# A change to a kernel

A Trainium2 kernel in raw Bass. Each change is traced through the code before it is run; then its result is given, and at the end why.

## The inputs

From the reference program:

~~~python
kernel_name = 'mk_xattn_seq_d4_seqx_r8_4e1169'
~~~

The reference program's inputs, by name, type and shape:

~~~text
x: float32 [2, 256, 128]
ctx_1024: float32 [2, 512, 128]
itok_BxS2_4_31999: int32 [2, 512]
ctxb_2048x64: float32 [2, 512, 64]
mask_BxS2_bf1: bool [2, 512]
L0_xattn_qkv_w: float32 [384, 128]
L0_xattn_qkv_b: float32 [384]
L0_xattn_self_out_w: float32 [128, 128]
L0_xattn_self_out_b: float32 [128]
L0_xattn_q_w: float32 [128, 128]
L0_xattn_q_b: float32 [128]
L0_xattn_kv_w: float32 [256, 128]
L0_xattn_kv_b: float32 [256]
L0_xattn_cross_out_w: float32 [128, 128]
L0_xattn_cross_out_b: float32 [128]
L0_xattn_w12: float32 [1024, 128]
L0_xattn_b12: float32 [1024]
L0_xattn_w3: float32 [128, 512]
L0_xattn_b3: float32 [128]
L0_xattn_ln1_g: float32 [128]
L0_xattn_ln1_b: float32 [128]
L0_xattn_ln2_g: float32 [128]
L0_xattn_ln2_b: float32 [128]
L0_xattn_ln3_g: float32 [128]
L0_xattn_ln3_b: float32 [128]
L1_xattn_A: float32 [64, 64]
L1_xattn_Bmat: float32 [128, 64]
L1_xattn_Cmat: float32 [64, 128]
L1_xattn_W_in: float32 [128, 128]
L1_xattn_b_in: float32 [128]
L1_xattn_W_qkv: float32 [384, 128]
L1_xattn_b_qkv: float32 [384]
L1_xattn_W_o: float32 [128, 128]
L1_xattn_b_o: float32 [128]
L1_xattn_W_prog: float32 [128, 64]
L1_xattn_b_prog: float32 [128]
L1_xattn_g1: float32 [128]
L1_xattn_beta1: float32 [128]
L1_xattn_g2: float32 [128]
L1_xattn_beta2: float32 [128]
L2_xattn_sa_wq: float32 [128, 128]
L2_xattn_sa_bq: float32 [128]
L2_xattn_sa_wk: float32 [128, 128]
L2_xattn_sa_bk: float32 [128]
L2_xattn_sa_wv: float32 [128, 128]
L2_xattn_sa_bv: float32 [128]
L2_xattn_sa_g: float32 [128]
L2_xattn_sa_b: float32 [128]
L2_xattn_ca_wq: float32 [128, 128]
L2_xattn_ca_bq: float32 [128]
L2_xattn_ca_wk: float32 [128, 128]
L2_xattn_ca_bk: float32 [128]
L2_xattn_ca_wv: float32 [128, 128]
L2_xattn_ca_bv: float32 [128]
L2_xattn_ca_g: float32 [128]
L2_xattn_ca_b: float32 [128]
L2_xattn_ffn_w1: float32 [128, 128]
L2_xattn_ffn_b1: float32 [128]
L2_xattn_ffn_w2: float32 [128, 128]
L2_xattn_ffn_b2: float32 [128]
L2_xattn_ffn_g: float32 [128]
L2_xattn_ffn_b: float32 [128]
L3_xattn_Wq: float32 [128, 128]
L3_xattn_Wk: float32 [128, 128]
L3_xattn_Wv: float32 [128, 128]
L3_xattn_Wo: float32 [128, 128]
L3_xattn_g_q: float32 [128]
L3_xattn_g_c: float32 [128]
L3_xattn_g_out: float32 [128]
~~~

## The kernel

This version passes the check below. Parts that the changes do not touch are left out, as marked.

~~~python
from contextlib import ExitStack
import numpy as np
import concourse.bass as bass
from concourse import mybir
ALU = mybir.AluOpType
ACT = mybir.ActivationFunctionType
AX_X = mybir.AxisListType.X
F32 = mybir.dt.float32
BF16 = mybir.dt.bfloat16
U8 = mybir.dt.uint8
B, T, D = 2, 256, 128
S2 = 512
QT = T // 128
S_STATE, P_PROG, F_FF = 64, 64, 512
BIG = 1e30
PARTS = 3
TERM_ROWS = 96
MASK_ROW = 48
TERMS = 6
Q_TERM = [0, 0, 0, 1, 1, 2]
K_TERM = [0, 1, 2, 0, 1, 0]
HEADS = [16, 16, 8, 16, 16, 16]
KEYS = [T, S2, S2, T, S2, S2]
SA0, CA0, CA1, SA2, CA2, CA3 = range(6)
SCALE = [8 ** -0.5, 8 ** -0.5, 0.25, 1.0 / 16.0, 1.0, 8 ** -0.5]
UNITS = [(layer, b) for layer in range(6) for b in range(B)]
W_COLS = {}
# ... lines 28 to 35 left out
W_TOTAL = _at
W_FIRST = W_COLS["o0"][0]
W_NEXT = W_COLS["w12"][0]
ONES_AT = (0, 1, 2, 3, 4, 10)
COLS = ["bq0", "bk0", "bq1", "bk1", "bq2", "bk2", "bq3", "bk3", "bq4", "bk4", "g_ln1", "b_ln1", "g_ln2", "b_ln2",
        "g_x1", "b_x1", "g_x2", "b_x2", "b_in", "g_sa", "b_sa", "g_ca", "b_ca", "b_f1", "g_q", "g_c"] + \
       [f"b12_{i}" for i in range(8)]
COL = {n: i for i, n in enumerate(COLS)}
ROWS = ["bv0", "bo0", "bv1", "bo1", "b3", "bv2", "bo2", "bprog", "bv3", "bv4", "bf2"]
ROW = {n: i for i, n in enumerate(ROWS)}
TOKS = ["g_ln1", "b_ln1", "g_ln2", "b_ln2", "g_ln3", "b_ln3", "g_sa", "b_sa", "g_ca", "b_ca", "g_ffn", "b_ffn", "g_out"]
TOK = {n: i for i, n in enumerate(TOKS)}
def bf16_parts(x):
    parts = []
    x = np.float32(x)
    for _ in range(PARTS):
        p = np.float32((np.array(x, np.float32).view(np.uint32) & np.uint32(0xFFFF0000)).view(np.float32))
        if p != 0:
            parts.append(float(p))
        x = np.float32(x - p)
    return parts
SLOPES = (2.0 ** (-8.0 * np.arange(1, 17, dtype=np.float32) / 16)).astype(np.float32)
SLOPE_PARTS = [(h, p) for h in range(16) for p in bf16_parts(SLOPES[h])]
SLOPE_OF = [[n for n, (hh, _) in enumerate(SLOPE_PARTS) if hh == h] for h in range(16)]
ROOT2 = float(np.sqrt(np.float32(2.0)))
POWERS = [SLOPE_OF[h][0] for h in range(1, 16, 2)]
assert all(len(SLOPE_OF[h]) == 1 for h in range(1, 16, 2)) and all(b - a == POWERS[1] - POWERS[0] for a, b in zip(POWERS, POWERS[1:]))
GROUPS = [(u, g) for u, (layer, _) in enumerate(UNITS) for g in range(HEADS[layer] // 4)]
GROUP_AT = {ug: gi for gi, ug in enumerate(GROUPS)}
STEPS = [(gi, kt) for gi, (u, _) in enumerate(GROUPS) for kt in range(KEYS[UNITS[u][0]] // 128)]
STEP_AT = {s: n for n, s in enumerate(STEPS)}
RING = 3
WARM_UP = (14, 3, 2, 1)
FIRST_BURST = 10
IN_SCAN = [("maskprep",), ("mod1",), ("mod2",), ("flag",), ("pre", 0), ("preT", 0), ("pre", 1), ("preT", 1)] + \
          [x for u in (8, 9) for x in (("kproj", u), ("ksplit", u), ("kload", u), ("vproj", u))] + \
          [("cnorm", 10), ("cT", 10), ("kproj", 10), ("ksplit", 10), ("kload", 10), ("vproj", 10),
           ("cnorm", 11), ("cT", 11), ("kproj", 11), ("ksplit", 11), ("vproj", 11)]
PIECES = {"mod1": 2, "mod2": 2, "flag": 1, "pre": 2, "preT": 2, "kproj": 4, "vproj": 4, "cT": 4}
PIECE_AT = {6 + 4 * n: x for n, x in enumerate((item, i) for item in IN_SCAN for i in range(PIECES.get(item[0], 0)))}
assert max(PIECE_AT) < T - 8
def heads_of(gi):
    u, g = GROUPS[gi]
    if UNITS[u][0] == SA0:
        first = 8 * (g % 2) + g // 2
        return list(range(first, first + 8, 2))
    return list(range(4 * g, 4 * g + 4))
def slots(gi):
    h = heads_of(gi)
    return slice(h[0], h[3] + 1, h[1] - h[0])
def exp_scale(gi):
    return ROOT2 if UNITS[GROUPS[gi][0]][0] == SA0 and heads_of(gi)[0] % 2 == 0 else 1.0
def last_step(u):
    return max(n for n, (gi, _) in enumerate(STEPS) if GROUPS[gi][0] == u) + 1
def tiles(gi):
    n = S2 // KEYS[UNITS[GROUPS[gi][0]][0]]
    return [(qt, j, n) for qt in range(QT) for j in range(0, 4, n)]
def chain(u):
    layer = UNITS[u][0]
# ... lines 95 to 111 left out
def layer_of(item):
    return UNITS[item[1]][0]
def parts(item):
    kind, layer = item[0], UNITS[GROUPS[item[1]][0]][0] if item[0] in ("scores", "shift", "finish") else None
    if kind == "scores":
        last = item[2] == len(tiles(item[1])) - 1
# ... lines 118 to 146 left out
def needs():
    n = {}
    def line(items, *first):
        before = list(first)
        for item in items:
            n.setdefault(item, []).extend(before)
            before = [item]
    last_group = lambda u: GROUP_AT[(u, HEADS[UNITS[u][0]] // 4 - 1)]
    last_values = lambda u: ("values", last_step(u) - 1)
    for gi, (u, g) in enumerate(GROUPS):
        layer, b = UNITS[u]
# ... lines 158 to 160 left out
        for kt in range(KEYS[layer] // 128):
# ... lines 162 to 168 left out
        gi, kt = STEPS[s]
# ... lines 170 to 175 left out
    for u, (layer, b) in enumerate(UNITS):
# ... lines 177 to 194 left out
    for item, what in ((("kload", 0), "k0"), (("qload", 1), "q1"), (("kload", 1), "k1"), (("kload", 4), "late")):
# ... lines 196 to 207 left out
        line([("vproj", u)], ("vclear", u))
    for b in range(B):
        line([("kload", 2 + b)], ("kclear", b))
    order = [0, 1, 2, 3, 4, 5, 6, 7]
    source = {6: [("xT", 0)], 7: [("xT", 1)], 4: [("cT", 4)], 5: [("cT", 5)]}
    for i, u in enumerate(order):
        line([("kproj", u), *([] if UNITS[u][0] in (SA0, SA2) else [("krest", u)]), ("ksplit", u), ("kload", u)], *source.get(u, []), *([("ksplit", order[i - 1])] if i else []))
        line([("vproj", u)], *source.get(u, []))
    line([("kload", 5)], last_values(0))
    line([("kload", 11)], ("scan",), last_values(7))
    contexts = [4, 5]
    line([("ctxstats",)], ("kproj", 1))
    for i, u in enumerate(contexts):
        line([("cnorm", u), ("cT", u)], ("ctxstats",))
        if i:
            line([("cnorm", u)], ("cT", contexts[i - 1]))
            line([("cT", u)], ("kproj", contexts[i - 1]), ("vproj", contexts[i - 1]))
    for f in range(4):
        line([("glu", 3, f)], ("ffout", 2))
    line([("relu", 9)], ("ffout", 8))
    line([("win", 4)], ("ffout", 3))
    line([("win", 5)], ("uproj", 4))
    line([("oproj", 5), ("warm", 0), ("nT", 5, "a"), ("warm", 1), ("win", 5), ("warm", 2), ("uproj", 5), ("warm", 3), ("scan",)])
    line([("scan",)], ("uproj", 4), ("uproj", 5), ("finish", last_group(5)), ("vproj", 5), ("kload", 5), last_values(1))
    for b in range(B):
        line([("xT", b), ("qproj", 2 * SA2 + b), ("qsplit", 2 * SA2 + b), ("qload", 2 * SA2 + b)], ("scan",))
        line([("ssm", b)], ("xT", b), ("shift", GROUP_AT[(6, 0)]))
# ... lines 235 to 237 left out
    for kind in ("qproj", "kproj", "vproj"):
        line([(kind, 7)], ("shift", GROUP_AT[(6, 0)]))
    return n
def last_values_of(gi):
    return ("values", STEP_AT[(gi, KEYS[UNITS[GROUPS[gi][0]][0]] // 128 - 1)])
IN_RING = {"scores", "shift", "finish", "attnT", "oproj", "nT", "qproj", "kproj", "vproj", "glu", "ffout", "relu",
           "win", "uproj", "ssm", "xT", "cT", "mod1", "mod2", "flag", "pre", "preT"}
FIRST = {"inputs": 3.0, "step": 0.03, "values": -0.6, "shift": 1.24, "finish": 0.5, "drain": 0.5, "triangle": -0.6, "scores": 0.0}
CHAIN_FIRST, EXTRA_FIRST = 0.51, -0.45
AHEAD = 3
IDLE = 0.3
LEAD = 4
HOP = 0.25
def schedule():
    need = needs()
    done, free, ring, uses, out = {}, {}, [0.0] * RING, 0, []
    extra = {k for k in need if k[0] in ("kproj", "krest", "ksplit", "kload", "vproj", "cnorm", "cT", "ctxstats")
             and (len(k) == 1 or UNITS[k[1]][0] not in (SA0, SA2))}
    left = dict(need)
    at_group = 0
# ... lines 258 to 260 left out
        for item, before in left.items():
# ... lines 262 to 300 left out
        _, item, marks, t = best
        kind = item[0]
        for engine, end in marks:
            free[engine] = end
        if kind in IN_RING:
# ... lines 306 to 328 left out
SCHED = schedule()
BANK = {}
# ... lines 331 to 337 left out
IN_CHAIN = {"stats", "pow", "norm", "tokd", "zadd", "outmul"}
CHAIN = {}
# ... lines 340 to 345 left out
SIDE = {}
# ... lines 347 to 352 left out
KSPLITS = [i[1] for i in SCHED if i[0] == "ksplit"]
KRESTS = [i[1] for i in SCHED if i[0] == "krest"]
CNORMS = [i[1] for i in SCHED if i[0] == "cnorm"]
NORM_COLS = {(SA0, "a"): ("g_ln1", "b_ln1"), (CA0, "a"): ("g_ln2", "b_ln2"), (CA0, "c"): ("g_x1", "b_x1"),
             (CA1, "a"): ("g_x2", "b_x2"), (SA2, "a"): ("g_sa", "b_sa"), (CA2, "a"): ("g_ca", "b_ca"),
             (CA2, "c"): ("g_q", None)}
NORM_TOKS = {(SA0, "a"): ("g_ln1", "b_ln1"), (CA0, "a"): ("g_ln2", "b_ln2"), (CA0, "b"): ("g_ln3", "b_ln3"),
             (SA2, "a"): ("g_sa", "b_sa"), (CA2, "a"): ("g_ca", "b_ca"), (CA2, "b"): ("g_ffn", "b_ffn")}
RMS = {(CA2, "c"), (CA3, "a")}
FROM_X = {(CA0, "c"), (CA1, "a"), (CA2, "c")}
EPS = {True: 1e-6, False: 1e-5}
def build_program(nc, x_tok, x_t, ctx_tok, ctx_t, probs, mask, w, cols, rows, toks, ident, dist, slopes, tri, ones, out):
    with ExitStack() as stack:
        def sb(name, shape, dt=F32):
            return stack.enter_context(nc.sbuf_tensor(name, shape, dt))
        def sem(name):
            return stack.enter_context(nc.semaphore(name))
        w_sb = sb("w_sb", [128, W_TOTAL])
        col_sb = sb("col_sb", [128, len(COLS)])
        row_sb = sb("row_sb", [1, len(ROWS), 128])
        tok_sb = sb("tok_sb", [128, len(TOKS), 128])
        id_sb = sb("id_sb", [128, 128])
# ... lines 375 to 377 left out
        ones_row = sb("ones_row", [1, 128])
        inv_col = sb("inv_col", [128, 1])
# ... lines 380 to 382 left out
        probs_sb = sb("probs_sb", [128, B, 4, P_PROG])
        mask_sb = sb("mask_sb", [1, B, S2], U8)
        flag_row = sb("flag_row", [1, B])
        flag = sb("flag", [128, B])
        pmean = sb("pmean", [P_PROG, B])
        modrow = sb("modrow", [1, B, 128])
# ... lines 389 to 403 left out
        X = [sb(f"X{b}", [128, QT, D]) for b in range(B)]
# ... lines 405 to 407 left out
        XT = [sb(f"XT{b}", [128, T]) for b in range(B)]
# ... lines 409 to 415 left out
        kf = sb("kf", [128, S2])
        kp = [sb(f"kp{i}", [128, PARTS, S2], BF16) for i in range(2)]
# ... lines 418 to 428 left out
        cn = sb("cn", [128, 4, 128])
        cT = sb("cT", [128, S2])
        hT = sb("hT", [128, 4, T])
        mrow = w_sb[0:1, 0:B * S2 // 2].bitcast(BF16).rearrange("p (b t) -> p b t", b=B)
        UT = w_sb[0:S_STATE, 1024:1024 + T * B].rearrange("p (t b) -> p t b", b=B)
        G = w_sb[0:S_STATE, 1536:1536 + T * B].rearrange("p (t b) -> p t b", b=B)
        kp_self = [w_sb[:, at:at + PARTS * T // 2].bitcast(BF16).rearrange("p (n t) -> p n t", n=PARTS) for at in (W_COLS["q1"][0], W_COLS["w3"][0])]
        spare = sb("spare", [128, 1])
        ring = [stack.enter_context(nc.psum_tensor(f"ring{k}", [128, 512], F32)) for k in range(RING)]
        st_ps = [stack.enter_context(nc.psum_tensor(f"st_ps{i}", [128, 1024], F32)) for i in range(2)]
        o_ps = stack.enter_context(nc.psum_tensor("o_ps", [128, 512], F32))
        scan_ps = st_ps[0][0:S_STATE, 0:512]
        z_dram = {u: nc.dram_tensor(f"z_scratch{u}", (16, T, 8), F32).ap() for u in range(12) if UNITS[u][0] in (SA2, CA2)}
# ... lines 442 to 453 left out
        late_cleared = sem("late_cleared")
# ... lines 455 to 468 left out
        keys_split = sem("keys_split")
# ... lines 470 to 474 left out
        values_done = sem("values_done")
# ... lines 476 to 479 left out
        cn_done = sem("cn_done")
        mask_done = sem("mask_done")
# ... lines 482 to 486 left out
        def W(name, k=128):
            at, n = W_COLS[name]
            return w_sb[0:k, at:at + n]
        def C(name):
            return col_sb[:, COL[name]:COL[name] + 1]
        def v_pack(u):
            layer, b = UNITS[u]
            t = (v_self if layer in (SA0, SA2) else v_even if layer in (CA0, CA2) else v_odd)[b]
            return t[:, :].rearrange("p (t h c) -> p t h c", h=HEADS[layer], c=16 if HEADS[layer] == 16 else 32)
        def k_rows(u, first, end):
            layer, b = UNITS[u]
            if layer in (SA0, SA2):
                return k_odd[1][first:end, b * 16 * T:(b + 1) * 16 * T]
            return (k_odd if layer in (CA1, CA3) else k_even)[b][first:end, :]
        def q_rows(u, first, end):
            return q_pack[UNITS[u][1]][first:end, :]
        def head_dim(u):
            return D // HEADS[UNITS[u][0]]
        def q_term(u, n):
            return q_pack[UNITS[u][1]][n:TERMS * head_dim(u):TERMS, :]
        def k_term(u, n):
            layer, b = UNITS[u]
            end = TERMS * head_dim(u)
            if layer in (SA0, SA2):
                return k_odd[1][n:end:TERMS, b * 16 * T:(b + 1) * 16 * T]
            return (k_odd if layer in (CA1, CA3) else k_even)[b][n:end:TERMS, :]
        def claim(e, key):
            k, n = BANK[key]
            if n:
                e.wait_ge(bank_free[k], n)
            return ring[k]
        def filled(e, key):
            k, n = BANK[key]
            e.wait_ge(bank_full[k], n + 1)
            return ring[k]
        def taken(e, key):
            k, n = BANK[key]
            e.wait_ge(bank_free[k], n + 1)
        def full(key):
            return bank_full[BANK[key][0]]
        def free(key):
            return bank_free[BANK[key][0]]
        def key_parts(u):
            return kp_self[UNITS[u][1]] if UNITS[u][0] == SA2 else kp[KSPLITS.index(u) % 2]
        def landings(u):
            return 16 * (TERMS + (u in ONES_AT) + (UNITS[u][0] == CA3))
        def keys_free(e, i):
            if i >= 2 and UNITS[KSPLITS[i]][0] != SA2:
                e.wait_ge(k_landed[KSPLITS[i - 2]], landings(KSPLITS[i - 2]))
        def loaded(e, layer):
            if layer == SA0:
                e.wait_ge(in_first, 64)
            elif layer == CA0:
                e.wait_ge(in_next, 64)
            else:
                e.wait_ge(in_rest, 80)
        def chained(e, key):
            e.wait_ge(chain_s[UNITS[key[1]][1]], CHAIN[key])
        def source_ready(e, u):
            layer, b = UNITS[u]
            if layer == SA0:
                e.wait_ge(in_first, 64)
            elif layer == SA2:
                taken(e, ("xT", b))
            else:
                taken(e, ("nT", u - 2, {CA0: "a", CA1: "c", CA2: "a", CA3: "c"}[layer]))
        def query_source(u):
            layer, b = UNITS[u]
            return xT_in[:, b, :] if layer == SA0 else XT[b][:, :]
        def key_source(e, u):
            layer, b = UNITS[u]
            if layer in (SA0, SA2):
                source_ready(e, u)
                return query_source(u)
            if layer in (CA0, CA2):
                e.wait_ge(in_ctx, 16)
                return ctxT_sb[:, b, :]
            taken(e, ("cT", u))
            return cT[:, :]
# ... lines 566 to 665 left out
        def _(pe):
            pe.wait_ge(consts_set, 2)
            def bias_rows(dst, name, n):
                for i in range(n):
                    pe.matmul(dst[:, i * 128:(i + 1) * 128], ones_row[:, :], row_sb[:, ROW[name], :], start=(i == 0), stop=False, skip_group_check=True)
            def turn(key, src):
                dst = claim(pe, key)
                for qt in range(QT):
                    last = nc.tensor.transpose(dst[:, qt * 128:(qt + 1) * 128], src[:, qt, :], id_sb[:, :])
                last.then_inc(full(key), 1)
# ... lines 676 to 694 left out
            def shift(gi):
                dst = claim(pe, ("shift", gi))
                pe.wait_ge(shift_ready, gi + 1)
                for qt in range(QT):
                    last = nc.tensor.transpose(dst[0:8, qt * 64:(qt + 1) * 64].bitcast(BF16),
                                               shift_p[gi % 2][:, qt, :, :].rearrange("p a h -> p (a h)"), idb_sb[:, :])
                last.then_inc(full(("shift", gi)), 1)
# ... lines 702 to 719 left out
            def values(n):
# ... lines 721 to 747 left out
                else:
                    for j in range(4):
                        last = nc.tensor.matmul(o_ps[32 * j:32 * j + wide, 0:T], v[:, kt, heads_of(gi)[j], :], e[:, j * T:(j + 1) * T],
                                                start=(kt == 0), stop=(kt == last_kt), skip_group_check=True)
                last.then_inc(values_done, 1)
            def keep_clock(n):
                for _ in range(n):
                    nc.tensor.matmul(st_ps[1][:, 0:512], idb_sb[:, :], dist_sb[:, :, :].rearrange("p t k -> p (t k)"), start=True, stop=True)
            def piece(key, i):
                kind, last = key[0], None
                dst = claim(pe, key) if i == 0 else ring[BANK[key][0]]
                if kind == "mod1":
                    for kt in range(4):
                        last = nc.tensor.matmul(dst[0:P_PROG, i:i + 1], probs_sb[:, i, kt, :], inv_col[:, :], start=(kt == 0), stop=(kt == 3))
                elif kind == "mod2":
                    if i == 0:
                        taken(pe, ("mod1",))
                    to = dst[0:1, i * 128:(i + 1) * 128]
                    nc.tensor.matmul(to, ones_row[:, 0:1], row_sb[:, ROW["bprog"], :], start=True, stop=False)
                    last = nc.tensor.matmul(to, pmean[:, i:i + 1], W("prog", P_PROG), start=False, stop=True)
                elif kind == "flag":
                    pe.wait_ge(mask_done, 2)
                    last = nc.tensor.matmul(dst[:, 0:B], ones_row[:, :], flag_row[:, :], start=True, stop=True)
                elif kind == "pre":
                    b = key[1]
                    taken(pe, ("mod2",))
                    to = dst[:, i * 128:(i + 1) * 128]
                    nc.tensor.matmul(to, ones_row[:, :], modrow[:, b, :], start=True, stop=False)
                    last = nc.tensor.matmul(to, UT[:, i * 128:(i + 1) * 128, b], W("cmat", S_STATE), start=False, stop=True)
                elif kind == "preT":
                    taken(pe, ("pre", key[1]))
                    last = nc.tensor.transpose(dst[:, i * 128:(i + 1) * 128], X[key[1]][:, i, :], id_sb[:, :])
                elif kind == "cT":
                    pe.wait_ge(cn_done, CNORMS.index(key[1]) + 1)
                    last = nc.tensor.transpose(dst[:, i * 128:(i + 1) * 128], cn[:, i, :], id_sb[:, :])
                elif kind == "kproj":
                    layer, src = UNITS[key[1]][0], key_source(pe, key[1])
                    last = nc.tensor.matmul(dst[:, i * 128:(i + 1) * 128], W(f"k{layer}"), src[:, i * 128:(i + 1) * 128], start=True, stop=True)
                elif kind == "vproj":
                    layer, src = UNITS[key[1]][0], key_source(pe, key[1])
                    to = dst[:, i * 128:(i + 1) * 128]
                    if layer != CA3:
                        nc.tensor.matmul(to, ones_row[:, :], row_sb[:, ROW[f"bv{layer}"], :], start=True, stop=False)
                    last = nc.tensor.matmul(to, src[:, i * 128:(i + 1) * 128], W(f"v{layer}"), start=(layer == CA3), stop=True)
                if i == PIECES[kind] - 1:
                    last.then_inc(full(key), 1)
            def scan():
                for b in range(B):
                    taken(pe, ("uproj", 2 * CA1 + b))
                pe.wait_ge(exp_done, last_step(2 * CA1 + 1))
                nc.tensor.matmul(scan_ps, W("at", S_STATE), UT[:, :, :].rearrange("p t b -> p (t b)"),
                                 start=True, stop=False, skip_group_check=True).then_inc(scan_pre, 1)
                keep_clock(FIRST_BURST)
                for t in range(2, T):
                    pe.wait_ge(scan_g, t - 1)
                    nc.tensor.matmul(scan_ps[:, (t - 1) * B:t * B], W("at", S_STATE), G[:, t - 1, :], start=False,
                                     stop=(t == T - 1), skip_group_check=True).then_inc(scan_h, 1)
                    if t in PIECE_AT:
                        piece(*PIECE_AT[t])
                    keep_clock(1)
            for item in SCHED:
                kind = item[0]
                if item in IN_SCAN:
# ... lines 811 to 909 left out
                elif kind == "win":
                    u = item[1]
                    taken(pe, ("nT", u, "a"))
                    dst = claim(pe, item)
                    nc.tensor.matmul(dst[:, 0:T], W("win"), XT[UNITS[u][1]][:, :], start=True, stop=True).then_inc(full(item), 1)
                elif kind == "uproj":
                    u = item[1]
                    taken(pe, ("win", u))
                    dst = claim(pe, item)
                    nc.tensor.matmul(dst[0:S_STATE, 0:T], W("bmat"), hT[:, 0, :], start=True, stop=True).then_inc(full(item), 1)
                elif kind == "warm":
                    pe.wait_ge(exp_done, last_step(2 * CA1 + 1))
                    keep_clock(WARM_UP[item[1]])
                elif kind == "scan":
                    scan()
                elif kind == "ssm":
                    b = item[1]
                    dst = claim(pe, item)
                    for qt in range(QT):
                        last = nc.tensor.matmul(dst[:, qt * 128:(qt + 1) * 128], G[:, qt * 128:(qt + 1) * 128, b], W("cmat", S_STATE), start=True, stop=True)
                    last.then_inc(full(item), 1)
        @block.scalar
        def _(act):
            act.dma_start(id_sb[:, :], ident).then_inc(in_ident, 16)
            act.dma_start(row_sb[:, :, :], rows).then_inc(in_first, 16)
            act.dma_start(dist_sb[:, :, :], dist).then_inc(in_const, 16)
            act.dma_start(slope_sb, slopes[:, POWERS[0]:POWERS[-1] + 1:POWERS[1] - POWERS[0], :]).then_inc(in_const, 16)
            act.wait_ge(in_first, 64)
            nc.scalar.activation(half_b[:, :], col_sb[:, COL["b12_0"]:COL["b12_0"] + 4], ACT.Copy, scale=0.5).then_inc(half_set, 1)
            for item in SCHED:
                kind = item[0]
                if item in IN_SCAN:
                    continue
                if kind == "step":
                    n = item[1]
                    act.wait_ge(st_full, n + 1)
                    if n >= 3:
                        act.wait_ge(values_done, n - 2)
                    nc.scalar.activation(probs_e[n % 3][:, :], st_ps[n % 2][:, :], ACT.Exp, scale=exp_scale(STEPS[n][0])).then_inc(exp_done, 1)
                elif kind == "drain":
                    gi = item[1]
# ... lines 951 to 1006 left out
                elif item == ("kload", 0):
                    act.wait_ge(cleared["k0"], 1)
                    act.dma_start(k_rows(0, TERM_ROWS, TERM_ROWS + 2), ones[:, 0:16 * T]).then_inc(k_landed[0], 16)
                    for part in range(PARTS):
                        if part < 2:
                            act.wait_ge(k_parts[0], part + 1)
                        else:
                            act.wait_ge(keys_split, KSPLITS.index(0) + 1)
                        for n in range(TERMS):
                            if K_TERM[n] == part:
                                act.dma_start(k_term(0, n).rearrange("p (h t) -> p h t", t=T), kp[KSPLITS.index(0) % 2][:, part, 0:T]).then_inc(k_landed[0], 16)
                elif kind == "krest":
                    u = item[1]
                    n, i = KEYS[UNITS[u][0]], KSPLITS.index(u)
                    act.wait_ge(keys_rest, KRESTS.index(u) + 1)
                    nc.scalar.activation(kp[i % 2][:, 1, 0:n], kf[:, 0:n], ACT.Copy).then_inc(keys_second, 1)
                elif kind == "vproj":
                    u = item[1]
                    layer, b = UNITS[u]
                    hd, nkt = head_dim(u), KEYS[layer] // 128
                    src = filled(act, item)
                    if u < 6:
                        act.wait_ge(values_cleared, u + 1)
                    if layer == SA2:
                        act.wait_ge(values_done, last_step(2 * SA0 + b))
                    nc.scalar.activation(v_pack(u)[:, :, :, 0:hd], src[:, 0:nkt * 128].rearrange("p (t h d) -> p t h d", t=nkt, d=hd),
                                         ACT.Copy).then_inc(free(item), 1)
                elif kind == "glu":
                    u, f = item[1], item[2]
                    b = UNITS[u][1]
# ... lines 1037 to 1039 left out
                    act.wait_ge(half_set, 1)
                    nc.scalar.activation(glu_t[b][f % 2][:, :], src[:, 0:T], ACT.Tanh, scale=0.5, bias=half_b[:, f:f + 1]).then_inc(gate_done, 1)
                elif kind == "relu":
                    src = filled(act, item)
                    nc.scalar.activation(hT[:, 0, :], src[:, 0:T], ACT.Relu, bias=C("b_f1")).then_inc(free(item), 1)
                elif item == ("warm", 0):
                    nc.scalar.activation(spare[:, :], col_sb[:, 0:1], ACT.Silu)
                elif kind == "win":
                    src = filled(act, item)
                    nc.scalar.activation(hT[:, 0, :], src[:, 0:T], ACT.Identity, bias=C("b_in")).then_inc(free(item), 1)
                elif kind == "uproj":
                    src = filled(act, item)
                    nc.scalar.activation(UT[:, :, UNITS[item[1]][1]], src[0:S_STATE, 0:T], ACT.Copy).then_inc(free(item), 1)
                elif kind == "scan":
                    act.wait_ge(scan_pre, 1)
                    for t in range(1, T):
                        if t >= 2:
                            act.wait_ge(scan_h, t - 1)
                        nc.scalar.activation(G[:, t, :], scan_ps[:, (t - 1) * B:t * B], ACT.Silu).then_inc(scan_g, 1)
                    nc.scalar.activation(spare[:, :], col_sb[:, 0:1], ACT.Exp)
        @block.vector
        def _(dve):
            steps = [0]
            def own(ins):
                steps[0] += 1
                ins.then_inc(dve_step, 1)
            def after_own():
                dve.wait_ge(dve_step, steps[0])
# ... lines 1068 to 1080 left out
            def residual(u):
                b = UNITS[u][1]
                done = [SIDE[i] for i in SCHED[:SCHED.index(("oproj", u) if ("oproj", u) in BANK else ("zadd", u))] if i[0] == "tok" and UNITS[i[1]][1] == b]
                if done:
                    dve.wait_ge(side_s[b], max(done))
                else:
                    dve.wait_ge(in_next, 64)
            for item in SCHED:
# ... lines 1089 to 1190 left out
                elif kind == "qproj":
# ... lines 1192 to 1198 left out
                    scale = q_scale[:, :] if layer == SA0 else SCALE[layer]
                    nc.vector.tensor_scalar(qp[b][:, 0, :], src[:, 0:T], bias, scale, ALU.add, ALU.mult).then_inc(q_parts[b], 1)
                    nc.vector.tensor_scalar(qf[b][:, :], src[:, 0:T], bias, scale, ALU.add, ALU.mult).then_inc(free(item), 1)
                elif kind == "qsplit":
                    u = item[1]
# ... lines 1204 to 1212 left out
                        nc.vector.tensor_copy(qp[b][:, 1, :], qr[b][:, :]).then_inc(q_parts[b], 1)
                    dve.wait_ge(q_parts[b], at + 2)
                    nc.vector.tensor_tensor(qp[b][:, 2, :], qr[b][:, :], qp[b][:, 1, :], ALU.subtract).then_inc(q_parts[b], 1)
                elif kind == "kproj" and item in IN_SCAN:
                    u = item[1]
                    layer, i = UNITS[u][0], KSPLITS.index(u)
                    src = filled(dve, item)
                    if i:
                        dve.wait_ge(keys_split, i)
                    keys_free(dve, i)
                    bias = C(f"bk{layer}") if layer != CA3 else 0.0
                    nc.vector.tensor_scalar(kp[i % 2][:, 0, :], src[:, :], bias, None, ALU.add)
                    nc.vector.tensor_scalar(kf[:, :], src[:, :], bias, None, ALU.add).then_inc(free(item), 1)
                elif kind == "vproj" and item in IN_SCAN:
                    u = item[1]
                    layer, b = UNITS[u]
                    src = filled(dve, item)
                    dve.wait_ge(values_done, last_step({CA2: 2 * CA0, CA3: 2 * CA1}[layer] + b))
                    if layer == CA3:
                        dve.wait_ge(late_cleared, 4)
                        taken(dve, ("flag",))
                    scale = flag[:, b:b + 1] if layer == CA3 else 1.0
                    nc.vector.tensor_scalar(v_pack(u)[:, :, :, 0:head_dim(u)], src[:, :].rearrange("p (t h d) -> p t h d", t=4, d=head_dim(u)),
                                            scale, None, ALU.mult).then_inc(free(item), 1)
                elif kind == "cT" and item in IN_SCAN:
                    src = filled(dve, item)
                    nc.vector.tensor_scalar(cT[:, :], src[:, :], C("g_c"), None, ALU.mult).then_inc(free(item), 1)
                elif kind == "mod1":
                    src = filled(dve, item)
                    nc.vector.tensor_copy(pmean[:, :], src[0:P_PROG, 0:B]).then_inc(free(item), 1)
                elif kind == "mod2":
                    src = filled(dve, item)
                    nc.vector.tensor_copy(modrow[:, :, :], src[0:1, 0:B * 128].rearrange("p (b d) -> p b d", b=B)).then_inc(free(item), 1)
                elif kind == "flag":
                    src = filled(dve, item)
                    nc.vector.tensor_copy(flag[:, :], src[:, 0:B]).then_inc(free(item), 1)
                elif kind == "preT":
                    src = filled(dve, item)
                    nc.vector.tensor_copy(XT[item[1]][:, :], src[:, 0:T]).then_inc(free(item), 1)
                elif kind == "xT":
                    src = filled(dve, item)
                    nc.vector.tensor_tensor(XT[item[1]][:, :], src[:, 0:T], XT[item[1]][:, :], ALU.add).then_inc(free(item), 1)
                elif kind == "ksplit" and (UNITS[item[1]][0] in (SA0, SA2) or item in IN_SCAN):
                    u = item[1]
                    n, i = KEYS[UNITS[u][0]], KSPLITS.index(u)
                    p = key_parts(u)
# ... lines 1259 to 1261 left out
                    if UNITS[u][0] in (SA0, SA2):
                        b = UNITS[u][1]
                        nc.vector.tensor_tensor(p[:, 1, 0:n], kf[:, 0:n], kf[:, 0:n], ALU.max).then_inc(k_parts[b], 1)
                        dve.wait_ge(k_parts[b], 2 if UNITS[u][0] == SA0 else 4)
                    else:
                        own(nc.vector.tensor_copy(p[:, 1, 0:n], kf[:, 0:n]))
                        after_own()
                    nc.vector.tensor_tensor(p[:, 2, 0:n], kf[:, 0:n], p[:, 1, 0:n], ALU.subtract).then_inc(keys_split, 1)
                elif kind == "glu":
                    u, f = item[1], item[2]
                    b = UNITS[u][1]
                    dve.wait_ge(gate_done, GLUS.index(item) + 1)
                    src = filled(dve, item)
                    own(nc.vector.tensor_scalar(glu_a[b][:, :], src[:, 0:T], C(f"b12_{f}"), 0.5, ALU.add, ALU.mult))
# ... lines 1276 to 1301 left out
        def _(pool):
            steps = [0]
            def own(ins):
                steps[0] += 1
                ins.then_inc(pool_step, 1)
                pool.wait_ge(pool_step, steps[0])
            own(nc.gpsimd.memset(half[:, :], -0.5))
            for item in SCHED:
# ... lines 1310 to 1340 left out
                elif kind == "krest":
                    u = item[1]
                    n, i = KEYS[UNITS[u][0]], KSPLITS.index(u)
                    taken(pool, ("kproj", u))
                    nc.gpsimd.tensor_tensor(kf[:, 0:n], kf[:, 0:n], kp[i % 2][:, 0, 0:n], ALU.subtract).then_inc(keys_rest, 1)
                    pool.wait_ge(keys_rest, KRESTS.index(u) + 1)
                elif kind == "ksplit" and UNITS[item[1]][0] not in (SA0, SA2) and item not in IN_SCAN:
                    u = item[1]
                    n, i = KEYS[UNITS[u][0]], KSPLITS.index(u)
                    pool.wait_ge(keys_second, KRESTS.index(u) + 1)
                    nc.gpsimd.tensor_tensor(kp[i % 2][:, 2, 0:n], kf[:, 0:n], kp[i % 2][:, 1, 0:n], ALU.subtract).then_inc(keys_split, 1)
                    pool.wait_ge(keys_split, i + 1)
                elif kind == "triangle":
                    n = item[1]
                    gi, kt = STEPS[n]
                    pool.wait_ge(exp_done, n + 1)
                    if n - 2 in MASKED_AT:
                        pool.wait_ge(values_done, n - 1)
                    src = probs_e[n % 3][:, :].rearrange("p (j t) -> p j t", j=4)[:, :, kt * 128:(kt + 1) * 128]
                    nc.gpsimd.tensor_tensor(probs_m[n % 2][:, :, :], src, tri_sb[:, :].unsqueeze(1).broadcast_to([128, 4, 128]), ALU.mult).then_inc(masked, 1)
                    pool.wait_ge(masked, MASKED_AT[n] + 1)
                elif kind == "ctxstats":
# ... lines 1363 to 1404 left out
GLUS = [i for i in SCHED if i[0] == "glu"]
MASKED_AT = {n: i for i, n in enumerate(it[1] for it in SCHED if it[0] == "triangle")}
def kernel(**inputs):
# ... lines 1408 to 1413 left out
    def pad(m):
        return np.concatenate([m, np.zeros((128 - m.shape[0], m.shape[1]), m.dtype)], 0) if m.shape[0] < 128 else m
# ... lines 1416 to 1461 left out
    args = [nc.dram_tensor(k, v.shape, mybir.dt.from_np(v.dtype), kind="ExternalInput").ap() for k, v in arrays.items()]
    out = nc.dram_tensor("out_dram", (B, T, D), F32, kind="ExternalOutput").ap()
# ... lines 1464 to 1467 left out
~~~

## The check

Each version is built for the chip and then run in the instruction-level simulator with its race detector on. The run must end, and the outputs must be finite and agree with the reference within bounds. A version can fail by a data race, a semaphore race, a deadlock, NaN or inf, wrong values, a read of memory that it has not written, or a refusal by the build. The simulator fills memory that was never written with NaN and refuses most reads of bytes that still belong to an earlier tile.

## Change 1, to the kernel above

~~~diff
--- before.py
+++ after.py
@@ -67,12 +67,9 @@
 RING = 3
 WARM_UP = (14, 3, 2, 1)
 FIRST_BURST = 10
-IN_SCAN = [("maskprep",), ("mod1",), ("mod2",), ("flag",), ("pre", 0), ("preT", 0), ("pre", 1), ("preT", 1)] + \
-          [x for u in (8, 9) for x in (("kproj", u), ("ksplit", u), ("kload", u), ("vproj", u))] + \
-          [("cnorm", 10), ("cT", 10), ("kproj", 10), ("ksplit", 10), ("kload", 10), ("vproj", 10),
-           ("cnorm", 11), ("cT", 11), ("kproj", 11), ("ksplit", 11), ("vproj", 11)]
-PIECES = {"mod1": 2, "mod2": 2, "flag": 1, "pre": 2, "preT": 2, "kproj": 4, "vproj": 4, "cT": 4}
-PIECE_AT = {6 + 4 * n: x for n, x in enumerate((item, i) for item in IN_SCAN for i in range(PIECES.get(item[0], 0)))}
+IN_SCAN = [("pre", 0), ("preT", 0), ("pre", 1), ("preT", 1)]
+PIECES = {"pre": 2, "preT": 2}
+PIECE_AT = {12 + 4 * n: x for n, x in enumerate((item, i) for item in IN_SCAN for i in range(PIECES[item[0]]))}
 assert max(PIECE_AT) < T - 8
 def heads_of(gi):
     u, g = GROUPS[gi]
@@ -208,27 +205,36 @@
         line([("vproj", u)], ("vclear", u))
     for b in range(B):
         line([("kload", 2 + b)], ("kclear", b))
-    order = [0, 1, 2, 3, 4, 5, 6, 7]
-    source = {6: [("xT", 0)], 7: [("xT", 1)], 4: [("cT", 4)], 5: [("cT", 5)]}
+    order = [0, 1, 2, 3, 4, 5, 8, 9, 6, 7, 10, 11]
+    source = {6: [("xT", 0)], 7: [("xT", 1)], 4: [("cT", 4)], 5: [("cT", 5)], 10: [("cT", 10)], 11: [("cT", 11)]}
     for i, u in enumerate(order):
         line([("kproj", u), *([] if UNITS[u][0] in (SA0, SA2) else [("krest", u)]), ("ksplit", u), ("kload", u)], *source.get(u, []), *([("ksplit", order[i - 1])] if i else []))
         line([("vproj", u)], *source.get(u, []))
     line([("kload", 5)], last_values(0))
-    line([("kload", 11)], ("scan",), last_values(7))
-    contexts = [4, 5]
+    for b in range(B):
+        line([("kload", 2 * CA2 + b)], last_values(2 * CA0 + b))
+        line([("vproj", 2 * SA2 + b)], ("mod1",))
+        line([("vproj", 2 * CA2 + b)], last_values(2 * CA0 + b))
+        line([("vproj", 2 * CA3 + b)], ("flag",))
+    line([("kload", 10)], ("maskprep",))
+    line([("kload", 11)], ("maskprep",), last_values(7))
+    contexts = [4, 5, 10, 11]
     line([("ctxstats",)], ("kproj", 1))
     for i, u in enumerate(contexts):
         line([("cnorm", u), ("cT", u)], ("ctxstats",))
         if i:
             line([("cnorm", u)], ("cT", contexts[i - 1]))
             line([("cT", u)], ("kproj", contexts[i - 1]), ("vproj", contexts[i - 1]))
+    line([("mod1",), ("mod2",)], last_values(1))
+    line([("maskprep",), ("flag",)], ("oproj", 1))
     for f in range(4):
         line([("glu", 3, f)], ("ffout", 2))
     line([("relu", 9)], ("ffout", 8))
     line([("win", 4)], ("ffout", 3))
     line([("win", 5)], ("uproj", 4))
     line([("oproj", 5), ("warm", 0), ("nT", 5, "a"), ("warm", 1), ("win", 5), ("warm", 2), ("uproj", 5), ("warm", 3), ("scan",)])
-    line([("scan",)], ("uproj", 4), ("uproj", 5), ("finish", last_group(5)), ("vproj", 5), ("kload", 5), last_values(1))
+    line([("scan",)], ("uproj", 4), ("uproj", 5), ("finish", last_group(5)), ("mod2",), ("vproj", 9), ("kload", 9))
+    line([("cnorm", 10)], ("scan",))
     for b in range(B):
         line([("xT", b), ("qproj", 2 * SA2 + b), ("qsplit", 2 * SA2 + b), ("qload", 2 * SA2 + b)], ("scan",))
         line([("ssm", b)], ("xT", b), ("shift", GROUP_AT[(6, 0)]))
@@ -251,7 +257,7 @@
 def schedule():
     need = needs()
     done, free, ring, uses, out = {}, {}, [0.0] * RING, 0, []
-    extra = {k for k in need if k[0] in ("kproj", "krest", "ksplit", "kload", "vproj", "cnorm", "cT", "ctxstats")
+    extra = {k for k in need if k[0] in ("kproj", "krest", "ksplit", "kload", "vproj", "cnorm", "cT", "ctxstats", "mod1", "mod2", "maskprep", "flag")
              and (len(k) == 1 or UNITS[k[1]][0] not in (SA0, SA2))}
     left = dict(need)
     at_group = 0
@@ -756,19 +762,7 @@
             def piece(key, i):
                 kind, last = key[0], None
                 dst = claim(pe, key) if i == 0 else ring[BANK[key][0]]
-                if kind == "mod1":
-                    for kt in range(4):
-                        last = nc.tensor.matmul(dst[0:P_PROG, i:i + 1], probs_sb[:, i, kt, :], inv_col[:, :], start=(kt == 0), stop=(kt == 3))
-                elif kind == "mod2":
-                    if i == 0:
-                        taken(pe, ("mod1",))
-                    to = dst[0:1, i * 128:(i + 1) * 128]
-                    nc.tensor.matmul(to, ones_row[:, 0:1], row_sb[:, ROW["bprog"], :], start=True, stop=False)
-                    last = nc.tensor.matmul(to, pmean[:, i:i + 1], W("prog", P_PROG), start=False, stop=True)
-                elif kind == "flag":
-                    pe.wait_ge(mask_done, 2)
-                    last = nc.tensor.matmul(dst[:, 0:B], ones_row[:, :], flag_row[:, :], start=True, stop=True)
-                elif kind == "pre":
+                if kind == "pre":
                     b = key[1]
                     taken(pe, ("mod2",))
                     to = dst[:, i * 128:(i + 1) * 128]
@@ -777,18 +771,6 @@
                 elif kind == "preT":
                     taken(pe, ("pre", key[1]))
                     last = nc.tensor.transpose(dst[:, i * 128:(i + 1) * 128], X[key[1]][:, i, :], id_sb[:, :])
-                elif kind == "cT":
-                    pe.wait_ge(cn_done, CNORMS.index(key[1]) + 1)
-                    last = nc.tensor.transpose(dst[:, i * 128:(i + 1) * 128], cn[:, i, :], id_sb[:, :])
-                elif kind == "kproj":
-                    layer, src = UNITS[key[1]][0], key_source(pe, key[1])
-                    last = nc.tensor.matmul(dst[:, i * 128:(i + 1) * 128], W(f"k{layer}"), src[:, i * 128:(i + 1) * 128], start=True, stop=True)
-                elif kind == "vproj":
-                    layer, src = UNITS[key[1]][0], key_source(pe, key[1])
-                    to = dst[:, i * 128:(i + 1) * 128]
-                    if layer != CA3:
-                        nc.tensor.matmul(to, ones_row[:, :], row_sb[:, ROW[f"bv{layer}"], :], start=True, stop=False)
-                    last = nc.tensor.matmul(to, src[:, i * 128:(i + 1) * 128], W(f"v{layer}"), start=(layer == CA3), stop=True)
                 if i == PIECES[kind] - 1:
                     last.then_inc(full(key), 1)
             def scan():
@@ -804,7 +786,7 @@
                                      stop=(t == T - 1), skip_group_check=True).then_inc(scan_h, 1)
                     if t in PIECE_AT:
                         piece(*PIECE_AT[t])
-                    keep_clock(1)
+                    keep_clock(2 if t in PIECE_AT else 1)
             for item in SCHED:
                 kind = item[0]
                 if item in IN_SCAN:
@@ -928,6 +910,25 @@
                     for qt in range(QT):
                         last = nc.tensor.matmul(dst[:, qt * 128:(qt + 1) * 128], G[:, qt * 128:(qt + 1) * 128, b], W("cmat", S_STATE), start=True, stop=True)
                     last.then_inc(full(item), 1)
+                elif kind == "mod1":
+                    loaded(pe, CA1)
+                    dst = claim(pe, item)
+                    for b in range(B):
+                        for kt in range(4):
+                            last = nc.tensor.matmul(dst[0:P_PROG, b:b + 1], probs_sb[:, b, kt, :], inv_col[:, :], start=(kt == 0), stop=(kt == 3))
+                    last.then_inc(full(item), 1)
+                elif kind == "mod2":
+                    taken(pe, ("mod1",))
+                    dst = claim(pe, item)
+                    for b in range(B):
+                        to = dst[0:1, b * 128:(b + 1) * 128]
+                        nc.tensor.matmul(to, ones_row[:, 0:1], row_sb[:, ROW["bprog"], :], start=True, stop=False)
+                        last = nc.tensor.matmul(to, pmean[:, b:b + 1], W("prog", P_PROG), start=False, stop=True)
+                    last.then_inc(full(item), 1)
+                elif kind == "flag":
+                    pe.wait_ge(mask_done, 2)
+                    dst = claim(pe, item)
+                    nc.tensor.matmul(dst[:, 0:B], ones_row[:, :], flag_row[:, :], start=True, stop=True).then_inc(full(item), 1)
         @block.scalar
         def _(act):
             act.dma_start(id_sb[:, :], ident).then_inc(in_ident, 16)
@@ -1027,10 +1028,13 @@
                     src = filled(act, item)
                     if u < 6:
                         act.wait_ge(values_cleared, u + 1)
-                    if layer == SA2:
-                        act.wait_ge(values_done, last_step(2 * SA0 + b))
+                    if layer >= SA2:
+                        act.wait_ge(values_done, last_step({SA2: 2 * SA0, CA2: 2 * CA0, CA3: 2 * CA1}[layer] + b))
+                    if layer == CA3:
+                        act.wait_ge(late_cleared, 4)
+                        taken(act, ("flag",))
                     nc.scalar.activation(v_pack(u)[:, :, :, 0:hd], src[:, 0:nkt * 128].rearrange("p (t h d) -> p t h d", t=nkt, d=hd),
-                                         ACT.Copy).then_inc(free(item), 1)
+                                         ACT.Copy, scale=flag[:, b:b + 1] if layer == CA3 else 1.0).then_inc(free(item), 1)
                 elif kind == "glu":
                     u, f = item[1], item[2]
                     b = UNITS[u][1]
@@ -1057,6 +1061,15 @@
                             act.wait_ge(scan_h, t - 1)
                         nc.scalar.activation(G[:, t, :], scan_ps[:, (t - 1) * B:t * B], ACT.Silu).then_inc(scan_g, 1)
                     nc.scalar.activation(spare[:, :], col_sb[:, 0:1], ACT.Exp)
+                elif kind == "mod1":
+                    src = filled(act, item)
+                    nc.scalar.activation(pmean[:, :], src[0:P_PROG, 0:B], ACT.Copy).then_inc(free(item), 1)
+                elif kind == "mod2":
+                    src = filled(act, item)
+                    nc.scalar.activation(modrow[:, :, :], src[0:1, 0:B * 128].rearrange("p (b d) -> p b d", b=B), ACT.Copy).then_inc(free(item), 1)
+                elif kind == "flag":
+                    src = filled(act, item)
+                    nc.scalar.activation(flag[:, :], src[:, 0:B], ACT.Copy).then_inc(free(item), 1)
         @block.vector
         def _(dve):
             steps = [0]
@@ -1213,46 +1226,13 @@
                         nc.vector.tensor_copy(qp[b][:, 1, :], qr[b][:, :]).then_inc(q_parts[b], 1)
                     dve.wait_ge(q_parts[b], at + 2)
                     nc.vector.tensor_tensor(qp[b][:, 2, :], qr[b][:, :], qp[b][:, 1, :], ALU.subtract).then_inc(q_parts[b], 1)
-                elif kind == "kproj" and item in IN_SCAN:
-                    u = item[1]
-                    layer, i = UNITS[u][0], KSPLITS.index(u)
-                    src = filled(dve, item)
-                    if i:
-                        dve.wait_ge(keys_split, i)
-                    keys_free(dve, i)
-                    bias = C(f"bk{layer}") if layer != CA3 else 0.0
-                    nc.vector.tensor_scalar(kp[i % 2][:, 0, :], src[:, :], bias, None, ALU.add)
-                    nc.vector.tensor_scalar(kf[:, :], src[:, :], bias, None, ALU.add).then_inc(free(item), 1)
-                elif kind == "vproj" and item in IN_SCAN:
-                    u = item[1]
-                    layer, b = UNITS[u]
-                    src = filled(dve, item)
-                    dve.wait_ge(values_done, last_step({CA2: 2 * CA0, CA3: 2 * CA1}[layer] + b))
-                    if layer == CA3:
-                        dve.wait_ge(late_cleared, 4)
-                        taken(dve, ("flag",))
-                    scale = flag[:, b:b + 1] if layer == CA3 else 1.0
-                    nc.vector.tensor_scalar(v_pack(u)[:, :, :, 0:head_dim(u)], src[:, :].rearrange("p (t h d) -> p t h d", t=4, d=head_dim(u)),
-                                            scale, None, ALU.mult).then_inc(free(item), 1)
-                elif kind == "cT" and item in IN_SCAN:
-                    src = filled(dve, item)
-                    nc.vector.tensor_scalar(cT[:, :], src[:, :], C("g_c"), None, ALU.mult).then_inc(free(item), 1)
-                elif kind == "mod1":
-                    src = filled(dve, item)
-                    nc.vector.tensor_copy(pmean[:, :], src[0:P_PROG, 0:B]).then_inc(free(item), 1)
-                elif kind == "mod2":
-                    src = filled(dve, item)
-                    nc.vector.tensor_copy(modrow[:, :, :], src[0:1, 0:B * 128].rearrange("p (b d) -> p b d", b=B)).then_inc(free(item), 1)
-                elif kind == "flag":
-                    src = filled(dve, item)
-                    nc.vector.tensor_copy(flag[:, :], src[:, 0:B]).then_inc(free(item), 1)
                 elif kind == "preT":
                     src = filled(dve, item)
                     nc.vector.tensor_copy(XT[item[1]][:, :], src[:, 0:T]).then_inc(free(item), 1)
                 elif kind == "xT":
                     src = filled(dve, item)
                     nc.vector.tensor_tensor(XT[item[1]][:, :], src[:, 0:T], XT[item[1]][:, :], ALU.add).then_inc(free(item), 1)
-                elif kind == "ksplit" and (UNITS[item[1]][0] in (SA0, SA2) or item in IN_SCAN):
+                elif kind == "ksplit" and UNITS[item[1]][0] in (SA0, SA2):
                     u = item[1]
                     n, i = KEYS[UNITS[u][0]], KSPLITS.index(u)
                     p = key_parts(u)
@@ -1344,7 +1324,7 @@
                     taken(pool, ("kproj", u))
                     nc.gpsimd.tensor_tensor(kf[:, 0:n], kf[:, 0:n], kp[i % 2][:, 0, 0:n], ALU.subtract).then_inc(keys_rest, 1)
                     pool.wait_ge(keys_rest, KRESTS.index(u) + 1)
-                elif kind == "ksplit" and UNITS[item[1]][0] not in (SA0, SA2) and item not in IN_SCAN:
+                elif kind == "ksplit" and UNITS[item[1]][0] not in (SA0, SA2):
                     u = item[1]
                     n, i = KEYS[UNITS[u][0]], KSPLITS.index(u)
                     pool.wait_ge(keys_second, KRESTS.index(u) + 1)
~~~

### Trace

1. The hunks in order.
 - `IN_SCAN`, `PIECES` and `PIECE_AT` shrink to `pre` and `preT` (ring banks, X, XT).
 - `needs()` gets a twelve-unit `order` with 8, 9 ahead of 6, 7. It adds edges for kload, vproj, mod1/mod2, maskprep/flag, the scan and cnorm 10.
 - `extra` gains four kinds.
 - `piece` loses its mod1, mod2, flag, cT, kproj and vproj branches.
 - `keep_clock` becomes 2 at piece steps (st_ps[1]).
 - PE gains mod1, mod2 and flag outside the scan.
 - ACT vproj gains waits and a `flag` scale. ACT gains evacuations into pmean, modrow and flag.
 - DVE loses its in-scan branches, and its ksplit test narrows.
 - Pool's ksplit test widens to all cross units.

2. `PIECE_AT` by hand. Four items of two pieces give n = 0..7 at t = 12, 16, 20, 24, 28, 32, 36, 40. The maximum 40 is below `T - 8` = 248. Piece 0 of ("pre",0) claims its bank at t=12, and piece 1 at t=16 increments `full`. ("preT",0) at t=20 waits `taken(pe, ("pre", 0))`. UT columns 0..127 are written by uproj, and `scan` first waits `taken(pe, ("uproj", 2 * CA1 + b))`. This closes on that wait.

3. Does `pre` still find modrow filled? It waits `taken(pe, ("mod2",))`, an increment now issued by ACT's Copy with `.then_inc(free(item), 1)`. The need line puts ("mod2",) ahead of ("scan",), so ACT reaches mod2 before its scan loop. If mod2 came later, PE would stop in the scan at t=12; the added edge excludes this.

4. mod1 on PE: `loaded(pe, CA1)` waits `in_rest` 80 before reading `probs_sb`. That the probs DMA is one of those five is not printed. inv_col belongs to the constants behind `consts_set`, as the name and the passing code's order suggest; its writer is in left-out lines. Eight matmuls write columns 0 and 1 of one bank. For b=0, kt=0 starts and kt=3 stops before b=1 starts, so the second start clears bits only after the first group is finished, as the Trainium skill's PSUM page describes. Matmuls complete in program order, so `last.then_inc` covers all eight. The ACT reads are [64, 2] fp32 from PSUM and the write goes to SBUF, which is legal.

5. mod2: `taken(pe, ("mod1",))` orders pmean. The output lies on partition 0, columns 0..127 and then 128..255. Each pair is closed before the next starts. The ACT read of `src[0:1, 0:256]` follows `filled`. This is clean.

6. flag: PE waits `mask_done` 2, then claims a bank. ACT writes flag. Its later reads as `scale=flag[:, b:b + 1]` on the same engine need a wait, because issue order does not make a read-after-write safe. `taken(act, ("flag",))` supplies it, and `line([("vproj", 2 * CA3 + b)], ("flag",))` puts ACT's flag item first, so ACT does not wait for itself. The scale is a [128, 1] SBUF pointer, a form ACTIVATE takes. In layers other than CA3 it is 1.0.

7. maskprep now comes before the scan and writes `mrow`, which overlays partition 0, fp32 columns 0..511 of w_sb (1024 bf16 = 512 fp32). Which weights live there is in the left-out W_COLS lines. The new edge `line([("maskprep",), ("flag",)], ("oproj", 1))` is consistent with four layer-0 matrices dead after oproj 1. An edge orders schedule positions only; maskprep's own code is in the left-out lines, so nothing is found and nothing is certified.

8. Values: units 8 and 9 overwrite v_even, whose readers are the values matmuls of units 2 and 3. For b=0, CA2, ACT waits `values_done` at `last_step(4)`, where 2 * CA0 should be checked: CA0 is 1, so it is `last_step(2)`. Unit 10 waits `last_step(4)`, since CA1 is 2. Unit 6 waits `last_step(0)`. All three are the correct former owners. The schedule edge for CA2 places vproj after `last_values(2 + b)`. CA3 is scheduled after the scan through cT, and the scan follows finish of unit 5. There is no cycle here.

9. Cross keys: kproj 8..11 now have krest items, so KRESTS holds 2, 3, 4, 5, 8, 9, 10, 11. Pool's `keys_rest` and ACT's `keys_second` count by KRESTS index. If the items are issued in KRESTS order, counts 5..8 belong to the new units. The `order` edges make each kproj follow the previous ksplit, so the count order holds and kf has one owner at a time. Pool's ksplit operands are all SBUF, so GpSimd touches no PSUM. The ordinary kproj and vproj code for CA3, which has no `bk5` or `bv5` name, is in left-out lines.

10. kp reuse: KSPLITS is 0, 1, 2, 3, 4, 5, 8, 9, 6, 7, 10, 11. Unit 8 has i=6 and uses kp[0], waiting on unit 4's landing, the last user. Unit 9 has i=7, kp[1], waiting on unit 5. Units 6 and 7 have i=8, 9 and use kp_self. Unit 10 has i=10, kp[0]. Is unit 8's DMA read of kp[0] finished? `keys_free` waits `k_landed[KSPLITS[8]]`, which is unit 6, not 8. Unit 11 likewise waits on unit 7, not 9.

11. Following that question: unit 8's loads are scheduled before the scan by `("kload", 9)` and the unit order, while cnorm 10 comes after it. About 255 scan steps of two engines stand between, so the data cannot practically be overwritten early. An ordering edge is another matter. Unit 6's load is issued from ACT and unit 8's from SP, so unit 6 landing by itself proves nothing about unit 8. An edge could still come through PE: scores of unit 8 must wait for k_landed[8], and kproj 10 could follow them. Whether it does depends on the left-out schedule and scores lines. The kload wait lists for other units are also left out. This stays open as a possible race and is the sharpest risk found.

12. Keys for kload: k_even is rewritten for units 8 and 9 after `last_values(2 + b)` in the schedule. The kload 11 edge keeps `last_values(7)`, as SA2 uses k_odd[1]. The maskprep edge precedes kload 10 and 11. Semaphore waits of kload are in left-out lines.

13. Clock matmuls: `keep_clock(2)` writes st_ps[1] from PE only, the same bank as before, while scan_ps is in st_ps[0]. ACT's last exp read of st_ps[1] is covered by `pe.wait_ge(exp_done, last_step(2 * CA1 + 1))`. The count change touches no semaphore.

14. Removed waits: DVE's in-scan kproj, vproj and cT branches go with their items. The evacuators of kproj, cT and vproj outside the scan already serve units 2..5. The Pool and DVE ksplit conditions are exact complements, so no `keys_split` increment is lost or doubled.

15. Weighing: the printed new items are consistently guarded on each engine, and no cycle is visible. The riskiest new access printed in full is the scaled vproj read of flag, closed by `taken(act, ("flag",))`. Against a pass stands the indirect kp guard of step 10, a possible B dependent on unseen order. A pass is expected, with a data race as the main alternative.

Verdict before the run: it passes the check (chance of passing: 66 in 100).

### Result

The version failed with a data race.

~~~text
RaceCondition: Single-core race (core 0)
READ(XT1) without proper synchronization with prior op WRITE(XT1) which is DVE instruction #405, but this READ is only synchronized with DVE instructions through #404.
Prior Instruction I-6806 : DVE TensorCopy wait:S[bank_full1]>=78 out=[dt.float32@XT1_set:[[256, 128], [1, 256]]] in=[dt.float32@ring1_set:[[512, 128], [1, 256]]]  update:S[bank_free1]++1
Current Instruction I-6810 : DVE TensorTensor wait:S[bank_full0]>=79 out=[dt.float32@XT1_set:[[256, 128], [1, 256]]] in=[dt.float32@ring0_set:[[512, 128], [1, 256]], dt.float32@XT1_set:[[256, 128], [1, 256]]] op=AluOpType.add  update:S[bank_free0]++1
~~~

## Trying a fix

The read belongs to I-6810, the `xT` add into `XT1`; the prior write is I-6806, the `preT` copy, DVE #405. The add's own wait, `bank_full0` 79, concerns its ring0 operand; DVE is ordered only through #404. Queue order does not order this read-after-write. Deleting the in-scan DVE branches set it off: their work and waits had stood after `preT`; likely those ordered it. The copy raises `bank_free1` to 78 (fill 78), so `taken(dve, ("preT", item[1]))` before the add supplies the edge for both batches. The slip of step 10 is mended too: at i=10 and 11 `keys_free` waits for units 6 and 7, which use `kp_self`; the former `kp` users are 8 and 9.

~~~diff
--- before.py
+++ after.py
@@ -538,6 +538,7 @@
             return 16 * (TERMS + (u in ONES_AT) + (UNITS[u][0] == CA3))
         def keys_free(e, i):
-            if i >= 2 and UNITS[KSPLITS[i]][0] != SA2:
-                e.wait_ge(k_landed[KSPLITS[i - 2]], landings(KSPLITS[i - 2]))
+            before = [u for u in KSPLITS[i % 2:i:2] if UNITS[u][0] != SA2]
+            if before and UNITS[KSPLITS[i]][0] != SA2:
+                e.wait_ge(k_landed[before[-1]], landings(before[-1]))
         def loaded(e, layer):
             if layer == SA0:
@@ -1232,4 +1233,5 @@
                 elif kind == "xT":
                     src = filled(dve, item)
+                    taken(dve, ("preT", item[1]))
                     nc.vector.tensor_tensor(XT[item[1]][:, :], src[:, 0:T], XT[item[1]][:, :], ALU.add).then_inc(free(item), 1)
                 elif kind == "ksplit" and UNITS[item[1]][0] in (SA0, SA2):
~~~

The wait asks for `bank_free1` 78, which the `preT` copy itself supplies earlier on the same queue, so it orders #405 and cannot deadlock. `keys_free` now names unit 8 for unit 10 and unit 9 for unit 11; each count is 96. If unit 8's load stood behind that wait, the run would hang, though its place before the scan makes this unlikely. Losing the incidental wait on units 6 and 7, or another access that relied on the deleted branches, remains the main risk. Chance of passing: 75 in 100.

The patched version passed the check.

The pass confirms the `preT` wait: the patch cures the reported fault, which lies in `XT1`, for the check and gives up no part of the change. No race is reported for batch 0; the wait stands there too. The patched version was not run on a chip. The `keys_free` hunk was not run alone, so the run does not prove it. Any call of `keys_free` that remains after the change stands in left-out lines. The forecast's "its place before the scan" for unit 8's load goes beyond the printed lines: the added scan edge names only `("kload", 9)`.

## Why change 1 failed

By the rule, the reader must be ordered behind its writer by a wait on an increment of that writer or of something ordered after it, or by an explicit drain; the VectorE page names the semaphore for a same-engine read-after-write. Before the change, in-scan `after_own()` waits and further ring claims followed `preT` 1. The page's measurements also lost the stale read after one intervening DVE op. Here `xT` 0 likely intervenes, and the scan's steps from t=41 come between.

On a chip. Only the checker objects to this; by the code and the pages no harm to the result on a chip follows (not run).

The trace in hindsight. Step 14 stopped short. Its sentence "DVE's in-scan kproj, vproj and cT branches go with their items." is true, but the step checked only that moved items kept an evacuator and that `keys_split` increments balanced. It did not ask which surviving DVE pair had relied on the removed items' waits. Its "already serve units 2..5" is too wide for `cT`: `contexts = [4, 5]` gives that item outside the scan to units 4 and 5 only.

Step 2 traced `preT` on PE, and no step visited its DVE copy or the later reader. The new `IN_SCAN` ends with `("preT", 1)`, so no in-scan ring claim follows it. If the items rotate over the three banks, as is likely, the second item after `preT` 1 cannot force its release.

Step 10 rightly saw that `keys_free` names units 6 and 7; that is a different place from the reported race. The patched version names units 8 and 9 there. Step 11's claim that unit 8's loads come before the scan "by `("kload", 9)` and the unit order" is not supported by the printed edges: the unit order chains each kproj to the previous ksplit, so `("kload", 9)` places ksplit 8 before the scan, but not kload 8.

To carry over. When work is moved off an engine, list the surviving same-engine write-then-read pairs that stood on either side of it, and check that each reader still waits on an increment from its writer or from something ordered after that writer, or stands behind an explicit drain.
